# PSUM hand-over waits on the tensor engine in a software-pipelined GroupNorm and windowed-attention kernel with hand-written semaphores

A Trainium2 kernel in raw Bass, reviewed for correctness before it was run.

## The reference

~~~python
import numpy as np
import jax
import jax.numpy as jnp
def _softmax(x, axis=-1):
    return jax.nn.softmax(x, axis=axis)
def _gelu(x):
    return jax.nn.gelu(x, approximate=True)
def _silu(x):
    return jax.nn.silu(x)
def _sigmoid(x):
    return jax.nn.sigmoid(x)
def _layernorm(x, axis=-1, eps=1e-5):
    m = jnp.mean(x, axis=axis, keepdims=True)
    v = jnp.var(x, axis=axis, keepdims=True)
    return (x - m) / jnp.sqrt(v + eps)
def _scatter_add(tgt, idx, src, axis=0):
    return tgt.at[idx].add(src)
def _segment_sum(src, seg, n):
    return jax.ops.segment_sum(src, seg, n)
kernel_name = 'mk_conv_preact_d1_conv_nhwc32_7d4a07'
def setup_inputs(seed: int = 0):
    np.random.seed(seed)
    _w = jnp.asarray
    def _rec_inputs():
        import jax
        import jax.numpy as jnp
        _gk = jax.random.key(seed)
        x = -0.0001333 + 0.9999 * jax.random.normal(jax.random.fold_in(_gk, 1), (128, 224, 32, 32), jnp.float32)
        return x
    x = _rec_inputs()
    def _L0_conv_setup():
        import jax, jax.numpy as jnp
        import numpy as np
        WS = 8
        HEADS = 8
        def _forward(x, Wq, Wk, Wv, Wo, bo, pos_emb, scale):
            b, c, H, W = x.shape
            nh, nw = (H // WS, W // WS)
            n = nh * nw
            m = WS * WS
            inner = Wq.shape[1]
            d = inner // HEADS
            xh = x.transpose(0, 2, 3, 1)
            q = xh @ Wq
            k = xh @ Wk
            v = xh @ Wv
            def win(t):
                t = t.reshape(b, nh, WS, nw, WS, inner)
                t = t.transpose(0, 1, 3, 2, 4, 5).reshape(b, n, m, inner)
                t = t.transpose(0, 2, 1, 3)
                t = t.reshape(b, m, n, HEADS, d).transpose(0, 1, 3, 2, 4)
                return t
            q2, k2, v2 = (win(q), win(k), win(v))
            q2 = q2 * scale
            sim = jnp.einsum('bmhid,bmhjd->bmhij', q2, k2) + pos_emb
            attn = jax.nn.softmax(sim, axis=-1)
            o = jnp.einsum('bmhij,bmhjd->bmhid', attn, v2)
            o = o.transpose(0, 1, 3, 2, 4).reshape(b, m, n, inner)
            o = o.transpose(0, 2, 1, 3)
            o = o @ Wo + bo
            o = o.reshape(b, nh, nw, WS, WS, c).transpose(0, 1, 3, 2, 4, 5)
            o = o.reshape(b, H, W, c)
            return o.transpose(0, 3, 1, 2)
        key = jax.random.key(seed)
        ks = jax.random.split(key, 8)
        b, dim, H, W = (128, 224, 32, 32)
        inner = 224
        n_win = H // WS * (W // WS)
        return {'x': jax.random.normal(ks[0], (b, dim, H, W), dtype=jnp.float32), 'Wq': jax.random.normal(ks[1], (dim, inner), dtype=jnp.float32) * 0.02, 'Wk': jax.random.normal(ks[2], (dim, inner), dtype=jnp.float32) * 0.02, 'Wv': jax.random.normal(ks[3], (dim, inner), dtype=jnp.float32) * 0.02, 'Wo': jax.random.normal(ks[4], (inner, dim), dtype=jnp.float32) * 0.02, 'bo': jax.random.normal(ks[5], (dim,), dtype=jnp.float32) * 0.02, 'pos_emb': jax.random.normal(ks[6], (1, 1, HEADS, n_win, n_win), dtype=jnp.float32), 'scale': jnp.ones((1,), dtype=jnp.float32)}
    _L0_conv_all = _L0_conv_setup()
    _L0_conv_in = {k: v for k, v in _L0_conv_all.items() if k in ('Wq', 'Wk', 'Wv', 'Wo', 'bo', 'pos_emb', 'scale', )}
    del _L0_conv_all
    return {
        "x": x,
        "L0_conv_Wq": _L0_conv_in["Wq"],
        "L0_conv_Wk": _L0_conv_in["Wk"],
        "L0_conv_Wv": _L0_conv_in["Wv"],
        "L0_conv_Wo": _L0_conv_in["Wo"],
        "L0_conv_bo": _L0_conv_in["bo"],
        "L0_conv_pos_emb": _L0_conv_in["pos_emb"],
        "L0_conv_scale": _L0_conv_in["scale"],
    }
def reference(x, L0_conv_Wq, L0_conv_Wk, L0_conv_Wv, L0_conv_Wo, L0_conv_bo, L0_conv_pos_emb, L0_conv_scale):
    import jax
    import jax.numpy as jnp
    def _L0_conv_ref(x, Wq, Wk, Wv, Wo, bo, pos_emb, scale):
        import jax, jax.numpy as jnp
        import numpy as np
        WS = 8
        HEADS = 8
        def _forward(x, Wq, Wk, Wv, Wo, bo, pos_emb, scale):
            b, c, H, W = x.shape
            nh, nw = (H // WS, W // WS)
            n = nh * nw
            m = WS * WS
            inner = Wq.shape[1]
            d = inner // HEADS
            xh = x.transpose(0, 2, 3, 1)
            q = xh @ Wq
            k = xh @ Wk
            v = xh @ Wv
            def win(t):
                t = t.reshape(b, nh, WS, nw, WS, inner)
                t = t.transpose(0, 1, 3, 2, 4, 5).reshape(b, n, m, inner)
                t = t.transpose(0, 2, 1, 3)
                t = t.reshape(b, m, n, HEADS, d).transpose(0, 1, 3, 2, 4)
                return t
            q2, k2, v2 = (win(q), win(k), win(v))
            q2 = q2 * scale
            sim = jnp.einsum('bmhid,bmhjd->bmhij', q2, k2) + pos_emb
            attn = jax.nn.softmax(sim, axis=-1)
            o = jnp.einsum('bmhij,bmhjd->bmhid', attn, v2)
            o = o.transpose(0, 1, 3, 2, 4).reshape(b, m, n, inner)
            o = o.transpose(0, 2, 1, 3)
            o = o @ Wo + bo
            o = o.reshape(b, nh, nw, WS, WS, c).transpose(0, 1, 3, 2, 4, 5)
            o = o.reshape(b, H, W, c)
            return o.transpose(0, 3, 1, 2)
        return _forward(x, Wq, Wk, Wv, Wo, bo, pos_emb, scale)
    def _gn(v, G=16, eps=1e-5):
        B_, H_, W_, C_ = v.shape
        g = v.reshape(B_, H_, W_, G, C_ // G)
        m = jnp.mean(g, axis=(1, 2, 4), keepdims=True)
        s = jnp.var(g, axis=(1, 2, 4), keepdims=True)
        return ((g - m) / jnp.sqrt(s + eps)).reshape(v.shape)
    def _ln_c(v, eps=1e-6):
        m = jnp.mean(v, axis=-1, keepdims=True)
        s = jnp.var(v, axis=-1, keepdims=True)
        return (v - m) / jnp.sqrt(s + eps)
    def _ln_t(v, eps=1e-5):
        m = jnp.mean(v, axis=-1, keepdims=True)
        s = jnp.var(v, axis=-1, keepdims=True)
        return (v - m) / jnp.sqrt(s + eps)
    def _to_tokens(v):
        B_, H_, W_, C_ = v.shape
        return v.reshape(B_, H_ * W_, C_)
    def _from_tokens(t, like):
        return t.reshape(like.shape)
    x = x + _L0_conv_ref(_gn(x), L0_conv_Wq, L0_conv_Wk, L0_conv_Wv, L0_conv_Wo, L0_conv_bo, L0_conv_pos_emb, L0_conv_scale)
    return x
_drawn_inputs = setup_inputs
def setup_inputs(seed=0):
    import zlib
    import numpy as np
    out = dict(_drawn_inputs(seed))
    spreads = {}
    factors = {'L0_conv_Wq': 4.301, 'L0_conv_Wk': 4.295, 'L0_conv_pos_emb': 2.827}
    for name, (base, spread) in spreads.items():
        noise = np.random.default_rng([zlib.crc32(name.encode()), seed]).standard_normal(out[name].shape)
        drawn = base * np.exp(spread * noise) if base else spread * noise
        out[name] = jnp.asarray(drawn.astype(out[name].dtype))
    for name, factor in factors.items():
        out[name] = (out[name] * factor).astype(out[name].dtype)
    return out
~~~

## The kernel before

This version failed with a data race:

~~~text
PsumBankConflict: PSUM bank conflict (core 0): DVE READ(ps_vo) and the earlier PE WRITE(ps_vo) both use PSUM bank 1, partitions 0-31, and nothing orders them: the earlier instruction is PE instruction #26 and engine DVE is only synchronized with PE instructions through #19. Two engines may not access one 2048-byte PSUM bank within the same 32-partition quadrant at the same time, reads included and whether or not their bytes overlap (here partitions 0-111 on PE and 0-127 on DVE): the bank is one single-ported RAM per partition and the hardware does not arbitrate. On trn2 the NEFF runs to completion and NRT reports TRAINIUM_NC_ERROR_TYPE_PSUM_COLLISION (NRT_EXEC_COMPLETED_WITH_ERR, code 1004), a colliding read can return corrupted data and a colliding Activation or DVE write is mostly dropped; measured for every pairing of a PE write, an Activation read or write and a DVE read or write in one block, clean across quadrants and across banks. Order the two with a semaphore wait, or put them on different banks. (neuron-cc's scheduler fences such pairs, in a pass concourse does not run; Tile serializes the accesses to each PSUM bank.)
Prior Instruction I-218 :  PE Matmult wait:S[summed_x]>=4 out=[dt.float32@ps_vo_set:[[512, 112], [1, 32]]] in=[dt.float32@part_set:[[32, 112], [1, 32]], dt.float32@ones_set:[[112, 112], [1, 112]]] start_tensor_calc=True stop_tensor_calc=True tile_size=(128, 128) tile_position=(0, 0)  update:S[totals]++1
[cut]
~~~

~~~python
from contextlib import ExitStack
import concourse.bass as bass
from concourse import mybir
from concourse.alu_op_type import AluOpType as ALU
ACT = mybir.ActivationFunctionType
AX = mybir.AxisListType
F32 = mybir.dt.float32
F32R = mybir.dt.float32r
I32 = mybir.dt.int32
B, C, HH, WW = 128, 224, 32, 32
WS = 8
NW = HH // WS
TOK = HH * WW
CH, CP = 2, C // 2
HEADS = 8
D = C // HEADS
DP = 32
HG = 2
HPG = HEADS // HG
WIN = NW * NW
PAIRS = 4
TILE = 128
T2 = 2
STEPS = B * TOK // (T2 * TILE)
HALVES = STEPS // 2
HTOK = TOK // 2
G = 16
GROUP_N = C * HH * (WW // G)
EPS = 1e-5
MASK = -1e30
UNIT = T2 * HG * PAIRS
XBUFS = 4
LOAD_LEAD, RSUM_LEAD, SQ_LEAD, RSQ_LEAD, STAT_LEAD = 9, 8, 7, 6, 5
NORM_LEAD, SPLIT_LEAD, PROJ_LEAD = 4, 3, 2
OUT_LAG, FINAL_LAG, STORE_LAG = 2, 3, 6
PERIOD = 4 * XBUFS
FIRST = -LOAD_LEAD
LOOP_AT = 4
ROUNDS = (STEPS - 4 * 3 - LOOP_AT) // PERIOD
LOOP_END = LOOP_AT + ROUNDS * PERIOD
LAST = STEPS + STORE_LAG - 2
def build(nc, x, wq, wk, wv, wo, bo, pos, scale, out):
    ctx = ExitStack()
    with ctx:
        def sb(name, shape, dt=F32):
            return ctx.enter_context(nc.sbuf_tensor(name, shape, dt))
        def sem(name):
            return ctx.enter_context(nc.semaphore(name))
        x_sb = sb("x_sb", [CP, XBUFS, CH, TOK])
        sq = sb("sq", [CP, CH, TOK])
        part = sb("part", [CP, 2 * G])
        st = sb("st", [CP, 2 * G])
        var = sb("var", [CP, G])
        mean_w = sb("mean_w", [CP, WW])
        guess = sb("guess", [CP, G], I32)
        rstd = sb("rstd", [CP, G])
        half_var = sb("half_var", [CP, G])
        three_halves = sb("three_halves", [CP, G])
        newton = sb("newton", [CP, G])
        rstd_t = sb("rstd_t", [CP, TILE])
        xc = sb("xc", [CP, CH, HTOK])
        xn = sb("xn", [CP, CH, HTOK])
        xhi = sb("xhi", [CP, 2, CH, HTOK], F32R)
        xlo = sb("xlo", [CP, 2, CH, HTOK], F32R)
        q_bd = sb("q_bd", [128, 2, HG, HTOK // 32, HPG, 32])
        k_sb = sb("k_sb", [128, 2, HG, HTOK])
        v_sb = sb("v_sb", [128, 4, T2, HG * 128])
        sc = sb("sc", [128, 2, UNIT * 32])
        mx = sb("mx", [128, 2, UNIT])
        sm = sb("sm", [128, 2, UNIT])
        rs = sb("rs", [128, 2, UNIT])
        pt = sb("pt", [128, 2, T2 * HG, 128])
        o_f = sb("o_f", [128, 2, T2 * HG, TILE])
        ohi = sb("ohi", [128, 2, T2 * HG, TILE], F32R)
        olo = sb("olo", [128, 2, T2 * HG, TILE], F32R)
        wqk_f = sb("wqk_f", [CP, CH, 2 * 256])
        wqk = sb("wqk", [CP, 2, CH, 2 * 256], F32R)
        wv_f = sb("wv_f", [CP, CH, 256])
        wv_s = sb("wv_s", [CP, 2, CH, 256], F32R)
        wo_f = sb("wo_f", [128, HG, C])
        wo_s = sb("wo_s", [128, 2, HG, C], F32R)
        bo_sb = sb("bo_sb", [CP, CH])
        scale_sb = sb("scale_sb", [128, 1])
        pos_f = sb("pos_f", [128, HG, 32])
        pos_sb = sb("pos_sb", [128, HG, PAIRS, 32])
        ones = sb("ones", [CP, CP])
        ident = sb("ident", [128, 128])
        ps_qk = ctx.enter_context(nc.psum_tensor("ps_qk", [128, 512], F32))
        ps_vo = ctx.enter_context(nc.psum_tensor("ps_vo", [128, 512], F32))
        ps_s = ctx.enter_context(nc.psum_tensor("ps_s", [128, 512], F32))
        ps_t = ctx.enter_context(nc.psum_tensor("ps_t", [128, 512], F32))
        ps_pv = ctx.enter_context(nc.psum_tensor("ps_pv", [128, PAIRS, 512], F32))
        x_loaded = [sem(f"x_loaded{s}") for s in range(XBUFS)]
        y_stored = [sem(f"y_stored{s}") for s in range(XBUFS)]
        weights_loaded = sem("weights_loaded")
        zeroed = sem("zeroed")
        pos_ready = sem("pos_ready")
        ident_zero = sem("ident_zero")
        ident_ready = sem("ident_ready")
        w_hi = sem("w_hi")
        w_lo = sem("w_lo")
        summed_x = sem("summed_x")
        squared = sem("squared")
        totals = sem("totals")
        stats = sem("stats")
        refined = sem("refined")
        rstd_ready = sem("rstd_ready")
        centred = sem("centred")
        normed = sem("normed")
        x_hi = sem("x_hi")
        x_lo = sem("x_lo")
        qk_done = sem("qk_done")
        qk_kept = sem("qk_kept")
        v_done = sem("v_done")
        v_kept = sem("v_kept")
        scored = sem("scored")
        biased = sem("biased")
        maxed = sem("maxed")
        shifted = sem("shifted")
        exped = sem("exped")
        row_sum = sem("row_sum")
        inverted = sem("inverted")
        probs = sem("probs")
        transposed = sem("transposed")
        pt_kept = sem("pt_kept")
        pv_done = sem("pv_done")
        o_kept = sem("o_kept")
        o_hi = sem("o_hi")
        o_lo = sem("o_lo")
        projected = sem("projected")
        final = sem("final")
        STAT_OPS = 8
        NEWTON = 3
        ROOT_OPS = 4 * NEWTON
        def wait(eng, s, n, i, per_round):
            if isinstance(i, int):
                if n > 0:
                    eng.wait_ge(s, n)
            else:
                assert n > 0
                eng.wait_ge(s, n + i * per_round)
        def rounds(eng, step):
            for t in range(FIRST, LOOP_AT):
                step(t, 0)
            with eng.Fori(0, ROUNDS) as i:
                for t in range(LOOP_AT, LOOP_AT + PERIOD):
                    step(t, i)
            for t in range(LOOP_END, LAST + 1):
                step(t, 0)
        def per_step(eng, s, g, i, each=1):
            wait(eng, s, each * (g + 1), i, each * PERIOD)
        def per_half(eng, s, h, i, each=1):
            wait(eng, s, each * (h + 1), i, each * PERIOD // 2)
        def per_image(eng, s, b, i, each=1):
            wait(eng, s, each * (b + 1), i, each * PERIOD // 4)
        def image_at(t, lead):
            b, r = divmod(t + lead, 4)
            return b if r == 0 and 0 <= b < B else None
        def half_at(t, lead):
            h, r = divmod(t + lead, 2)
            return h if r == 0 and 0 <= h < HALVES else None
        def is_step(g):
            return 0 <= g < STEPS
        block = ctx.enter_context(nc.Block())
        @block.sync
        def _(sp):
            sp.wait_ge(zeroed, 4)
            n_w = 0
            def load_weights(dst, src):
                sp.dma_start(dst, src).then_inc(weights_loaded, 16)
            for kind, w in ((0, wq), (1, wk)):
                for ch in range(CH):
                    load_weights(wqk_f[:, ch, kind * 256:kind * 256 + 256].rearrange("p (h d) -> p h d", d=DP)[:, :, 0:D],
                                 w[ch * CP:(ch + 1) * CP, :].rearrange("p (h d) -> p h d", d=D))
                    n_w += 1
            for ch in range(CH):
                load_weights(wv_f[:, ch, :].rearrange("p (h d) -> p h d", d=DP)[:, :, 0:D],
                             wv[ch * CP:(ch + 1) * CP, :].rearrange("p (h d) -> p h d", d=D))
                n_w += 1
            for hg in range(HG):
                for h in range(HPG):
                    row = (hg * HPG + h) * D
                    load_weights(wo_f[h * DP:h * DP + D, hg, :], wo[row:row + D, :])
                    n_w += 1
                for h in range(HPG):
                    for a in range(2):
                        p0 = h * 32 + a * WIN
                        load_weights(pos_f[p0:p0 + WIN, hg, a * WIN:(a + 1) * WIN], pos[0, 0, hg * HPG + h])
                        n_w += 1
            sp.dma_start(bo_sb[:, :], bo.rearrange("(ch p) -> p ch", p=CP),
                         allow_slow_non_contiguous=True).then_inc(weights_loaded, 16)
            load_weights(scale_sb[:, :], scale.partition_broadcast(128))
            assert n_w + 2 == N_WEIGHTS
            def step(t, i):
                b = image_at(t, -STORE_LAG)
                if b is not None:
                    per_step(sp, final, 4 * b + 3, i)
                    sp.dma_start(out[b + i * XBUFS].rearrange("(ch p) y z -> p ch (y z)", p=CP) if isinstance(i, int)
                                 else out[bass.ds(b + i * XBUFS, 1)].rearrange("o (ch p) y z -> p (o ch) (y z)", p=CP),
                                 x_sb[:, b % XBUFS]).then_inc(y_stored[b % XBUFS], 16)
                b = image_at(t, LOAD_LEAD)
                if b is not None:
                    wait(sp, y_stored[b % XBUFS], 16 * (b // XBUFS), i, 16)
                    sp.dma_start(x_sb[:, b % XBUFS],
                                 x[b + i * XBUFS].rearrange("(ch p) y z -> p ch (y z)", p=CP) if isinstance(i, int)
                                 else x[bass.ds(b + i * XBUFS, 1)].rearrange("o (ch p) y z -> p (o ch) (y z)", p=CP)
                                 ).then_inc(x_loaded[b % XBUFS], 16)
            rounds(sp, step)
            for s in range(XBUFS):
                sp.wait_ge(y_stored[s], 16 * (B // XBUFS))
        @block.tensor
        def _(pe):
            def split_product(dst, w_parts, x_parts, chunks):
                n = 0
                for a, c in ((0, 0), (0, 1), (1, 0)):
                    for ch in range(chunks):
                        last = nc.tensor.matmul(dst, w_parts(a, ch), x_parts(c, ch),
                                                start=(n == 0), stop=(n == 3 * chunks - 1))
                        n += 1
                return last
            x_parts = (xhi, xlo)
            o_parts = (ohi, olo)
            def project_qk(u, j, i):
                h, hg = divmod(u, 2)
                if hg == 0 and j == 0:
                    per_half(pe, x_hi, h, i)
                    per_half(pe, x_lo, h, i)
                n = 2 * u + j
                wait(pe, qk_kept, n, i, 2 * PERIOD)
                c0 = (j * HG + hg) * 128
                split_product(ps_qk[:, :], lambda a, ch: wqk[:, a, ch, c0:c0 + 128],
                              lambda c, ch: x_parts[c][:, h % 2, ch, :], CH).then_inc(qk_done, 1)
            def project_v(g, i):
                h = g // 2
                per_step(pe, final, g - PROJ_LEAD - FINAL_LAG, i)
                b = image_at(g - PROJ_LEAD, STAT_LEAD)
                if b is not None:
                    wait(pe, stats, STAT_OPS * b + 1, i, STAT_OPS * XBUFS)
                for t2 in range(T2):
                    tok = (g % 2) * 256 + t2 * TILE
                    last = split_product(ps_vo[:, t2 * 256:t2 * 256 + 256],
                                         lambda a, ch: x_parts[a][:, h % 2, ch, tok:tok + TILE],
                                         lambda c, ch: wv_s[:, c, ch, :], CH)
                last.then_inc(v_done, 1)
            def step(t, i):
                if is_step(t):
                    if t % 2 == 0:
                        per_half(pe, qk_kept, t // 2, i, 4)
                    per_step(pe, biased, t - 1, i)
                    for t2 in range(T2):
                        for hg in range(HG):
                            for pr in range(PAIRS):
                                m0 = (t % 2) * 16 + t2 * 8 + pr * 2
                                col = ((t2 * HG + hg) * PAIRS + pr) * 32
                                last = nc.tensor.matmul(
                                    ps_s[:, col:col + 32],
                                    q_bd[:, (t // 2) % 2, hg, m0 // 2].rearrange("p h i -> p (h i)"),
                                    k_sb[:, (t // 2) % 2, hg, m0 * WIN:m0 * WIN + 32], start=True, stop=True)
                    last.then_inc(scored, 1)
                if is_step(t - 1):
                    g = t - 1
                    per_step(pe, probs, g, i)
                    per_step(pe, pt_kept, g - 1, i)
                    for u in range(T2 * HG):
                        last = nc.tensor.transpose(ps_t[:, u * 128:(u + 1) * 128],
                                                   sc[:, g % 2, u * 128:(u + 1) * 128], ident[:, :])
                    last.then_inc(transposed, 1)
                b = image_at(t, STAT_LEAD)
                if b is not None:
                    per_image(pe, summed_x, b, i, 2)
                    per_step(pe, final, t - FINAL_LAG, i)
                    nc.tensor.matmul(ps_vo[0:CP, 0:2 * G], ones[:, :], part[:, :],
                                     start=True, stop=True).then_inc(totals, 1)
                u = t + PROJ_LEAD
                if is_step(u):
                    project_qk(u, 0, i)
                    project_v(u, i)
                if is_step(t - 1):
                    g = t - 1
                    per_step(pe, pt_kept, g, i)
                    per_step(pe, v_kept, g, i)
                    per_step(pe, o_kept, g - 1, i)
                    for un in range(T2 * HG):
                        t2, hg = divmod(un, HG)
                        for pr in range(PAIRS):
                            last = nc.tensor.matmul(ps_pv[:, pr, un * 128:(un + 1) * 128],
                                                    v_sb[pr * 32:pr * 32 + 32, g % 4, t2, hg * 128:(hg + 1) * 128],
                                                    pt[pr * 32:pr * 32 + 32, g % 2, un, :], start=True, stop=True)
                    last.then_inc(pv_done, 1)
                if is_step(u):
                    project_qk(u, 1, i)
                g = t - OUT_LAG
                if is_step(g):
                    per_step(pe, o_hi, g, i)
                    per_step(pe, o_lo, g, i)
                    last_v = min(t + PROJ_LEAD, STEPS - 1)
                    per_step(pe, v_kept, last_v, i)
                    if not is_step(u):
                        per_step(pe, final, g - 1, i)
                    for ch in range(CH):
                        last = split_product(ps_vo[0:CP, ch * 256:ch * 256 + 256],
                                             lambda a, hg: wo_s[:, a, hg, ch * CP:(ch + 1) * CP],
                                             lambda c, hg: o_parts[c][:, g % 2, hg::HG, :], HG)
                    last.then_inc(projected, 1)
            pe.wait_ge(ident_ready, 1)
            pe.wait_ge(zeroed, 7)
            pe.wait_ge(w_hi, 3)
            pe.wait_ge(w_lo, 3)
            rounds(pe, step)
        @block.scalar
        def _(act):
            act.wait_ge(weights_loaded, 16 * N_WEIGHTS)
            for hi, full in ((wqk, wqk_f), (wv_s, wv_f), (wo_s, wo_f)):
                nc.scalar.activation(hi[:, 0], full[:, :, :], ACT.Copy).then_inc(w_hi, 1)
            def keep_qk(u, j, i):
                h, hg = divmod(u, 2)
                wait(act, qk_done, 2 * u + j + 1, i, 2 * PERIOD)
                if j == 0 and hg == 0:
                    per_step(act, scored, 2 * h - 3, i)
                if j == 0:
                    for hd in range(HPG):
                        p = slice(hd * DP, hd * DP + DP)
                        last = nc.scalar.activation(q_bd[p, h % 2, hg, :, hd, :],
                                                    ps_qk[p, :].rearrange("p (m i) -> p m i", i=32),
                                                    ACT.Copy, scale=scale_sb[p, :])
                else:
                    last = nc.scalar.activation(k_sb[:, h % 2, hg, :], ps_qk[:, :], ACT.Copy)
                last.then_inc(qk_kept, 1)
            def step(t, i):
                if is_step(t - 1):
                    g = t - 1
                    per_step(act, transposed, g, i)
                    per_step(act, pv_done, g - 2, i)
                    nc.scalar.activation(pt[:, g % 2], ps_t[:, :].rearrange("p (u c) -> p u c", c=128),
                                         ACT.Copy).then_inc(pt_kept, 1)
                u = t + PROJ_LEAD
                if is_step(u):
                    keep_qk(u, 0, i)
                if is_step(t):
                    per_step(act, shifted, t, i)
                    nc.scalar.activation(sc[:, t % 2], sc[:, t % 2], ACT.Exp).then_inc(exped, 1)
                h = half_at(t, SPLIT_LEAD)
                if h is not None:
                    per_half(act, normed, h, i)
                    per_half(act, qk_done, h - 2, i, 4)
                    per_step(act, v_done, 2 * (h - 2) + 1, i)
                    nc.scalar.activation(xhi[:, h % 2], xn[:, :, :], ACT.Copy).then_inc(x_hi, 1)
                b = image_at(t, SQ_LEAD)
                if b is not None:
                    wait(act, x_loaded[b % XBUFS], 16 * (b // XBUFS + 1), i, 16)
                    per_image(act, summed_x, b - 1, i, 2)
                    nc.scalar.activation(sq[:, :, :], x_sb[:, b % XBUFS], ACT.Square).then_inc(squared, 1)
                if is_step(t - 1):
                    g = t - 1
                    per_step(act, pv_done, g, i)
                    per_step(act, projected, g - 2, i)
                    for hd in range(HPG):
                        p = slice(hd * DP, hd * DP + DP)
                        last = nc.scalar.activation(
                            o_f[p, g % 2].rearrange("p u (pr i) -> p u pr i", i=32),
                            ps_pv[p, :, :].rearrange("p pr (u h i) -> p u pr h i", u=T2 * HG, h=HPG)[:, :, :, hd, :],
                            ACT.Copy)
                    last.then_inc(o_kept, 1)
                if is_step(u):
                    keep_qk(u, 1, i)
            act.wait_ge(zeroed, 7)
            rounds(act, step)
        @block.vector
        def _(dve):
            nc.vector.memset(wqk_f[:, :, :], 0.0).then_inc(zeroed, 1)
            nc.vector.memset(wv_f[:, :, :], 0.0).then_inc(zeroed, 1)
            nc.vector.memset(wo_f[:, :, :], 0.0).then_inc(zeroed, 1)
            nc.vector.memset(pos_f[:, :, :], MASK).then_inc(zeroed, 1)
            nc.vector.memset(ones[:, :], 1.0).then_inc(zeroed, 1)
            nc.vector.memset(three_halves[:, :], 1.5).then_inc(zeroed, 1)
            nc.vector.memset(q_bd[:, :, :, :, :, :].rearrange("p a b c d e -> p (a b c d e)"), 0.0).then_inc(zeroed, 1)
            dve.wait_ge(w_hi, 3)
            dve.wait_ge(weights_loaded, 16 * N_WEIGHTS)
            nc.vector.tensor_copy(pos_sb[:, :, :, :], pos_f[:, :, :].unsqueeze(2).broadcast_to((128, HG, PAIRS, 32))).then_inc(pos_ready, 1)
            dve.wait_ge(pos_ready, 1)
            for parts, full in ((wqk, wqk_f), (wv_s, wv_f), (wo_s, wo_f)):
                nc.vector.tensor_tensor(parts[:, 1], full[:, :, :], parts[:, 0], ALU.subtract).then_inc(w_lo, 1)
            def stat_op(b, i, n, make):
                wait(dve, stats, STAT_OPS * b + n, i, STAT_OPS * XBUFS)
                make().then_inc(stats, 1)
            def stat_ops(b, i):
                mean, msq = st[:, 0:G], st[:, G:2 * G]
                two = (CP, G, WW // G)
                yield lambda: nc.vector.tensor_scalar(st[:, :], ps_vo[0:CP, 0:2 * G], 1.0 / GROUP_N, None, ALU.mult)
                yield lambda: nc.vector.tensor_copy(mean_w[:, :].rearrange("p (g w) -> p g w", g=G),
                                                    mean.unsqueeze(2).broadcast_to(two))
                yield lambda: nc.vector.scalar_tensor_tensor(var[:, :], mean, -1.0, mean, ALU.mult, ALU.mult)
                yield lambda: nc.vector.tensor_tensor(var[:, :], var[:, :], msq, ALU.add)
                yield lambda: nc.vector.tensor_scalar(var[:, :], var[:, :], 0.0, EPS, ALU.max, ALU.add)
                yield lambda: nc.vector.tensor_scalar(half_var[:, :], var[:, :], 0.5, None, ALU.mult)
                yield lambda: nc.vector.tensor_scalar(guess[:, :], var[:, :].bitcast(I32), 1, None, ALU.logical_shift_right)
                yield lambda: nc.vector.tensor_scalar(guess[:, :], guess[:, :], -1.0, float(0x5F3759DF), ALU.mult, ALU.add)
            def step(t, i):
                g = t - FINAL_LAG
                if is_step(g):
                    b = g // 4
                    per_step(dve, projected, g, i)
                    for ch in range(CH):
                        xs = x_sb[:, b % XBUFS, ch].rearrange("p (nh r nw c) -> p r nh nw c", nh=NW, r=WS, nw=NW)
                        for t2 in range(T2):
                            xr = xs[:, (g % 4) * T2 + t2]
                            c0 = ch * 256 + t2 * TILE
                            last = nc.vector.scalar_tensor_tensor(
                                xr, ps_vo[0:CP, c0:c0 + TILE].rearrange("p (c nh nw) -> p nh nw c", c=WS, nh=NW),
                                bo_sb[:, ch:ch + 1], xr, ALU.add, ALU.add)
                    last.then_inc(final, 1)
                todo = []
                bs = image_at(t, STAT_LEAD)
                if bs is not None:
                    todo = [lambda n=n, m=m: stat_op(bs, i, n, m) for n, m in enumerate(stat_ops(bs, i))]
                    per_image(dve, totals, bs, i)
                    per_half(dve, normed, 2 * bs - 1, i)
                    per_image(dve, rstd_ready, bs - 1, i)
                    todo.pop(0)()
                if is_step(t):
                    per_step(dve, scored, t, i)
                    nc.vector.tensor_tensor(
                        sc[:, t % 2].rearrange("p (t2 c) -> p t2 c", t2=T2),
                        ps_s[:, :].rearrange("p (t2 c) -> p t2 c", t2=T2),
                        pos_sb[:, :, :, :].rearrange("p hg pr c -> p (hg pr c)").unsqueeze(1).broadcast_to((128, T2, HG * PAIRS * 32)),
                        ALU.add).then_inc(biased, 1)
                if todo:
                    todo.pop(0)()
                rows = sc[:, t % 2].rearrange("p (u c) -> p u c", c=32)
                if is_step(t):
                    per_step(dve, biased, t, i)
                    nc.vector.reduce_max(mx[:, t % 2], rows, axis=AX.X).then_inc(maxed, 1)
                if todo:
                    todo.pop(0)()
                g = t - OUT_LAG
                if is_step(g):
                    per_step(dve, o_kept, g, i)
                    per_step(dve, projected, g - 2, i)
                    nc.vector.tensor_copy(ohi[:, g % 2], o_f[:, g % 2]).then_inc(o_hi, 1)
                if todo:
                    todo.pop(0)()
                if is_step(t):
                    per_step(dve, maxed, t, i)
                    nc.vector.tensor_tensor(rows, rows, mx[:, t % 2].unsqueeze(2).broadcast_to((128, UNIT, 32)),
                                            ALU.subtract).then_inc(shifted, 1)
                while todo:
                    todo.pop(0)()
                h = half_at(t, NORM_LEAD)
                if h is not None:
                    b, hh = divmod(h, 2)
                    per_image(dve, stats, b, i, STAT_OPS)
                    if hh == 0:
                        wait(dve, x_loaded[b % XBUFS], 16 * (b // XBUFS + 1), i, 16)
                    per_half(dve, normed, h - 1, i)
                    for ch in range(CH):
                        nc.vector.tensor_tensor(
                            xc[:, ch, :].rearrange("p (r nh w) -> p nh r w", nh=NW, w=WW),
                            x_sb[:, b % XBUFS, ch].rearrange("p (nh r w) -> p nh r w", nh=NW, r=WS)[:, :, hh * 4:hh * 4 + 4, :],
                            mean_w[:, :].unsqueeze(1).unsqueeze(1).broadcast_to((CP, NW, WS // 2, WW)),
                            ALU.subtract).then_inc(centred, 1)
                    per_half(dve, x_hi, h - 1, i)
                    per_half(dve, x_lo, h - 1, i)
                    per_half(dve, centred, h, i, CH)
                    per_image(dve, rstd_ready, b, i)
                    nc.vector.tensor_tensor(
                        xn[:, :, :].rearrange("p ch (r c n) -> p (ch r) c n", c=WS, n=WIN),
                        xc[:, :, :].rearrange("p ch (r n c) -> p (ch r) c n", c=WS, n=WIN),
                        rstd_t[:, :].rearrange("p (c n) -> p c n", n=WIN).unsqueeze(1).broadcast_to((CP, CH * WS // 2, WS, WIN)),
                        ALU.mult).then_inc(normed, 1)
                by_group = "p (y g w) -> p g y w"
                b = image_at(t, RSUM_LEAD)
                if b is not None:
                    wait(dve, x_loaded[b % XBUFS], 16 * (b // XBUFS + 1), i, 16)
                    per_image(dve, totals, b - 1, i)
                    nc.vector.tensor_reduce(part[:, 0:G], x_sb[:, b % XBUFS].rearrange("p ch n -> p (ch n)")
                                            .rearrange(by_group, g=G, w=WW // G),
                                            AX.XY, ALU.add).then_inc(summed_x, 1)
                b = image_at(t, RSQ_LEAD)
                if b is not None:
                    per_image(dve, squared, b, i)
                    nc.vector.tensor_reduce(part[:, G:2 * G], sq[:, :, :].rearrange("p ch n -> p (ch n)")
                                            .rearrange(by_group, g=G, w=WW // G),
                                            AX.XY, ALU.add).then_inc(summed_x, 1)
                u = t + PROJ_LEAD
                if is_step(u):
                    per_step(dve, v_done, u, i)
                    per_step(dve, pv_done, u - 4, i)
                    nc.vector.tensor_copy(v_sb[:, u % 4], ps_vo[:, :].rearrange("p (t c) -> p t c", t=T2)).then_inc(v_kept, 1)
                if is_step(t):
                    per_step(dve, exped, t, i)
                    nc.vector.reduce_sum(sm[:, t % 2], rows, axis=AX.X).then_inc(row_sum, 1)
                    per_step(dve, row_sum, t, i)
                    nc.vector.reciprocal(rs[:, t % 2], sm[:, t % 2]).then_inc(inverted, 1)
            rounds(dve, step)
        @block.gpsimd
        def _(pool):
            nc.gpsimd.memset(ident[:, :], 0.0).then_inc(ident_zero, 1)
            pool.wait_ge(ident_zero, 1)
            nc.gpsimd.affine_select(out=ident[:, :], in_=ident[:, :], compare_op=ALU.not_equal, fill=1.0,
                                    base=0, pattern=[[-1, 128]], channel_multiplier=1).then_inc(ident_ready, 1)
            def root(b, i):
                per_image(pool, stats, b, i, STAT_OPS)
                per_half(pool, normed, 2 * b - 1, i)
                n = 0
                y = guess[:, :].bitcast(F32)
                for k in range(NEWTON):
                    for make in (lambda: nc.gpsimd.tensor_tensor(newton[:, :], y, y, ALU.mult),
                                 lambda: nc.gpsimd.tensor_tensor(newton[:, :], newton[:, :], half_var[:, :], ALU.mult),
                                 lambda: nc.gpsimd.tensor_tensor(newton[:, :], three_halves[:, :], newton[:, :], ALU.subtract),
                                 lambda: nc.gpsimd.tensor_tensor(rstd[:, :], y, newton[:, :], ALU.mult)):
                        wait(pool, refined, ROOT_OPS * b + n, i, ROOT_OPS * XBUFS)
                        make().then_inc(refined, 1)
                        n += 1
                    y = rstd[:, :]
                per_image(pool, refined, b, i, ROOT_OPS)
                c2 = WS // 2
                by_token = (CP, c2, 2 * NW, NW)
                nc.gpsimd.tensor_tensor(
                    rstd_t[:, :].rearrange("p (c x nw) -> p c x nw", c=c2, nw=NW),
                    rstd[:, :].rearrange("p (nw c) -> p c nw", c=c2).unsqueeze(2).broadcast_to(by_token),
                    ones[:, 0:1].unsqueeze(1).unsqueeze(1).broadcast_to(by_token), ALU.mult).then_inc(rstd_ready, 1)
            def step(t, i):
                g = t - OUT_LAG
                if is_step(g):
                    per_step(pool, o_hi, g, i)
                    per_step(pool, projected, g - 2, i)
                    nc.gpsimd.tensor_tensor(olo[:, g % 2], o_f[:, g % 2], ohi[:, g % 2],
                                            ALU.subtract).then_inc(o_lo, 1)
                h = half_at(t, SPLIT_LEAD)
                if h is not None:
                    per_half(pool, x_hi, h, i)
                    nc.gpsimd.tensor_tensor(xlo[:, h % 2], xn[:, :, :], xhi[:, h % 2],
                                            ALU.subtract).then_inc(x_lo, 1)
                b = image_at(t, STAT_LEAD)
                if b is not None:
                    root(b, i)
                if is_step(t):
                    per_step(pool, inverted, t, i)
                    rows = sc[:, t % 2].rearrange("p (u c) -> p u c", c=32)
                    nc.gpsimd.tensor_tensor(rows, rows, rs[:, t % 2].unsqueeze(2).broadcast_to((128, UNIT, 32)),
                                            ALU.mult).then_inc(probs, 1)
            pool.wait_ge(zeroed, 7)
            rounds(pool, step)
N_WEIGHTS = 2 * CH + CH + HG * (HPG + 2 * HPG) + 2
_INS = ["x", "L0_conv_Wq", "L0_conv_Wk", "L0_conv_Wv", "L0_conv_Wo", "L0_conv_bo", "L0_conv_pos_emb", "L0_conv_scale"]
def kernel(**inputs):
    import numpy as np
    import concourse.bacc as bacc
    from concourse.bass_utils import run_bass_kernel_spmd
    nc = bacc.Bacc("TRN2", target_bir_lowering=False, num_devices=1)
    arrays, args = {}, []
    for name in _INS:
        a = np.ascontiguousarray(inputs[name])
        arrays[f"in_{name}"] = a
        args.append(nc.dram_tensor(f"in_{name}", a.shape, F32, kind="ExternalInput").ap())
    out = nc.dram_tensor("out_y", (B, C, HH, WW), F32, kind="ExternalOutput").ap()
    build(nc, *args, out)
    r = run_bass_kernel_spmd(nc, [arrays], core_ids=[0])
    return r.results[0]["out_y"]
~~~

## The change

One PSUM bank, `ps_vo`, serves in turn the GroupNorm totals, the V projection and the output projection, and the vector engine drains each result. The change makes the tensor engine wait on `v_kept` for step `t + PROJ_LEAD - 1` before it issues the totals matmul. The previous V tile has then left the bank before the totals overwrite it. The rest of the pipeline is unchanged.

~~~diff
--- before.py
+++ after.py
@@ -268,8 +268,9 @@
                 b = image_at(t, STAT_LEAD)
                 if b is not None:
                     per_image(pe, summed_x, b, i, 2)
                     per_step(pe, final, t - FINAL_LAG, i)
+                    per_step(pe, v_kept, t + PROJ_LEAD - 1, i)
                     nc.tensor.matmul(ps_vo[0:CP, 0:2 * G], ones[:, :], part[:, :],
                                      start=True, stop=True).then_inc(totals, 1)
                 u = t + PROJ_LEAD
                 if is_step(u):
~~~

## The check

The check is the build for the chip, then a run in the instruction-level simulator with its race detector on. The run must end, and the outputs must be finite and agree with the reference within bounds. The ways it can end:

A. it passes
B. a data race: two accesses to the same memory (SBUF, PSUM or DRAM) that nothing orders, a PSUM bank conflict among them
C. a semaphore race: a wait that different increments can meet, or an increment or clear that is not ordered with a wait and can change what the wait sees
D. deadlock or hang: instructions wait on each other for ever, whether the build finds the cycle, the simulator stops, or the run times out
E. NaN or inf turns up in an output or on the way
F. wrong values: finite, but they differ from the reference by more than the check allows
G. a read of memory that was never written or still holds another tile's data, or an access out of bounds
H. the build refuses the kernel: no space, an operand or instruction that the hardware rules do not allow, or a check of the builder such as low-precision accumulation
I. the chip stops the program with an error

## The review, before the run

**The new wait.** `image_at(t, STAT_LEAD)` fires at t = -5, -1, 3, …, 503.
- At t = -5 the count is 1 - 4 = -3, so no wait is emitted, and no V tile exists yet.
- At t = -1 it is `v_kept >= 1`. DVE raises that at its step -2 after `v_done >= 1`, which PE raised at its own step -2. There is no cycle.
- In the loop n is positive, so the assert in `wait` holds and the per-round stride is `PERIOD`.
- At t = 503 the count is 505, below the 512 increments.

From t = 3 on, the wait is already implied by the output projection of step t-1, which waits on `v_kept` for `last_v` = t+1. The reported pair, totals of image 1 against the copy of V tile 0, is now ordered.

**Other users of `ps_vo`.**
- Totals after `final`: `per_step(pe, final, t - FINAL_LAG, i)` covers the last output projection. Safe.
- V projection after totals: `project_v` waits for `STAT_OPS * b + 1`, so the first stat op has read the totals. Safe.
- Output projection after V: it waits on `v_kept` for `last_v`. Safe.
- Tail: `if not is_step(u)` adds the `final` wait that `project_v` would have made. Safe.

**V projection after the previous V copy.** `project_v(g)` has no `v_kept` wait of its own. It waits only on `final` for g - 5 and, every fourth step, on `stats`. Whether the copy of tile g-1 is ordered before it must come from elsewhere.
- t = -1, tile 1 over tile 0: the new wait covers it, and `stats >= 9` does too.
- t = 1, tile 3 over tile 2: PE first waits for `probs` of step 0. Pool raises it after `inverted`, which DVE issues after its `v_kept` of tile 2. Ordered, and the same chain holds afterwards.
- t = 0, tile 2 over tile 1: neither route exists.
  - `is_step(t - 1)` is false, so there is no `probs` wait.
  - `image_at(0, 5)` is None, so there is no totals or `stats` wait.
  - `final` for -3 gives n = -2, so nothing is emitted.
  - No output projection has run yet, since g = -3 at step -1.

PE's waits at t = 0 before `project_v(2)` are `qk_kept >= 4`, `x_hi >= 2` and `x_lo >= 2`. ACT raises `qk_kept` and `x_hi` in its step -1, where the newest DVE work that it has itself waited for is `normed >= 2`; anything newer it knows only through PE. DVE issued that in step -2, before even the copy of tile 0. Pool raises `x_lo` before `root(1)`, so it adds nothing newer.

PE's newest direct knowledge of DVE is `stats >= 9`, the first stat op of step -1. The copy of tile 1 is later in that same DVE step, after seven more stat ops. PE's matmuls for tile 2 and DVE's read of tile 1 therefore touch the same bank and bytes with no semaphore between them.

In time the copy probably finishes first, because PE is held up by ACT's copies. The earlier report, however, counts synchronized instructions ("only synchronized with PE instructions through #19"), so timing luck should not hide the pair. By that count, tile 1's last matmul is PE #44 and tile 2 starts at #73.

**Checked and found safe.**
- `ps_qk`: each product waits `qk_kept` for n.
- `ps_s`: waits `biased` for t-1.
- `ps_t`: waits `pt_kept` for g-1.
- `ps_pv`: waits `o_kept` for g-1.
- `xn`: waits `x_hi` and `x_lo` of the previous half.
- `part`: rewritten only after `totals` of the previous image.
- `v_sb`: four slots, freed by `pv_done` for u-4.

No shape, dtype or arithmetic changed. The build already accepted this program, and the edit adds one ordinary wait.

The least trusted place is `project_v(2)` at t = 0. The missing order is `v_kept` of g-1 inside `project_v`, of which the new wait covers only the steps that carry totals.

A 6%, B 89%, C 1%, D 1%, E 0.5%, F 1%, G 0.5%, H 0.5%, I 0.5%.

Forecast: B.

## The result

The version failed with a data race.

~~~text
PsumBankConflict: PSUM bank conflict (core 0): PE WRITE(ps_vo) and the earlier DVE READ(ps_vo) both use PSUM bank 1, partitions 0-31, and nothing orders them: the earlier instruction is DVE instruction #39 and engine PE is only synchronized with DVE instructions through #31. Two engines may not access one 2048-byte PSUM bank within the same 32-partition quadrant at the same time, reads included and whether or not their bytes overlap (here partitions 0-127 on DVE and 0-127 on PE): the bank is one single-ported RAM per partition and the hardware does not arbitrate. On trn2 the NEFF runs to completion and NRT reports TRAINIUM_NC_ERROR_TYPE_PSUM_COLLISION (NRT_EXEC_COMPLETED_WITH_ERR, code 1004), a colliding read can return corrupted data and a colliding Activation or DVE write is mostly dropped; measured for every pairing of a PE write, an Activation read or write and a DVE read or write in one block, clean across quadrants and across banks. Order the two with a semaphore wait, or put them on different banks. (neuron-cc's scheduler fences such pairs, in a pass concourse does not run; Tile serializes the accesses to each PSUM bank.)
Prior Instruction I-3986 : DVE TensorCopy wait:S[v_done]>=2 out=[dt.float32@v_sb_set+512:[[2048, 128], [1, 512]]] in=[dt.float32@ps_vo_set:[[512, 128], [1, 512]]]  update:S[v_kept]++1
Current Instruction I-273 :  PE Matmult out=[dt.float32@ps_vo_set:[[512, 128], [1, 256]]] in=[dt.float32r@wv_s_set:[[1024, 112], [1, 256]], dt.float32r@xhi_set+1024:[[2048, 112], [1, 128]]] start_tensor_calc=True stop_tensor_calc=False tile_size=(128, 128) tile_position=(0, 0) 
~~~

## The repair

A later version passed the same check. Against the failing version:

~~~diff
--- before.py
+++ after.py
@@ -232,7 +232,10 @@
                               lambda c, ch: x_parts[c][:, h % 2, ch, :], CH).then_inc(qk_done, 1)
             def project_v(g, i):
                 h = g // 2
-                per_step(pe, final, g - PROJ_LEAD - FINAL_LAG, i)
+                if is_step(g - PROJ_LEAD - FINAL_LAG):
+                    per_step(pe, final, g - PROJ_LEAD - FINAL_LAG, i)
+                else:
+                    per_step(pe, v_kept, g - 1, i)
                 b = image_at(g - PROJ_LEAD, STAT_LEAD)
                 if b is not None:
                     wait(pe, stats, STAT_OPS * b + 1, i, STAT_OPS * XBUFS)
~~~

## Why

**The fault.** `project_v` overwrites `ps_vo`, which the vector engine empties with the copy that raises `v_kept`. Its only waits are `per_step(pe, final, g - PROJ_LEAD - FINAL_LAG, i)` and, on steps with statistics, `stats`. Neither waits on `v_kept`. From g = 5 on, `final` still gives the order through DVE's program order: DVE raises the count for step t-3 at the head of its step t, after it has copied tile g-1 at step t-1. For g below 5 the `final` count is zero or negative, so `wait` emits nothing.

**Which trip.** The current instruction reads `xhi_set+1024`. One half of `xhi` is `CH * HTOK` = 1024 elements, so this is h = 1 at token 0. It is the first matmul of `project_v(2)`, at t = 0. The prior instruction waits for `v_done` 2 and writes `v_sb_set+512`, which is slot 1: the copy of tile 1, at DVE's t = -1.

**The two DVE numbers.**
- Setup is 11 instructions: seven memsets, `pos_sb`, three subtractions.
- t = -8 and t = -6 add one reduction each, giving #12 and #13.
- t = -5 adds eight stat operations, #14 to #21.
- t = -4 adds three for the first half and one reduction, to #25.
- t = -2 adds three for the second half, one reduction, and the copy of tile 0, #30.
- t = -1 adds eight stat operations, #31 to #38, and then the copy of tile 1, #39.

`project_v(1)` waited for `STAT_OPS * b + 1` = 9, and the ninth stat operation is #31. That is the message's "only synchronized with DVE instructions through #31".

Nothing at t = 0 moves PE further. There is no totals matmul, no `probs` wait because `is_step(t - 1)` is false, and no `final` wait. The `qk_kept`, `x_hi` and `x_lo` waits bring nothing newer: the latest DVE work that ACT or Pool has itself waited for by then is `normed >= 2`, which is #28.

**The change under review.** Its `v_kept` wait stands before the totals matmul. It orders the totals of t = -1 after DVE #30, and the earlier report does not return. There are no totals at t = 0, so it cannot reach this pair.

**The repair.** The `else` branch, `per_step(pe, v_kept, g - 1, i)`, removes the fault. For g = 2 PE waits for `v_kept >= 2`, which the completion of #39 itself raises. This cures the race, because the reading instruction now releases the bank. DVE's copy waits for `v_done >= 2`, raised by PE at t = -1, and nothing before it on DVE waits for PE's t = 0, so no cycle arises.

The `if` branch keeps the old `final` wait and changes nothing for g of 5 or more. For g = 0 the new count is zero. By the code, g = 1 was already covered by the totals wait and by `stats`. For g = 3 and 4, `probs` of step t-1 already covers it: Pool raises that after `inverted`, and DVE issues the reciprocal after its V copy. Only g = 2 needed the new wait.

From g = 5 on, the kept `final` wait orders the copy of tile g-1 through DVE's program order, and the `probs` chain and the output projection's `v_kept` wait cover it too. The passing run reported no race there.

**Not settled.** A wait for g = 2 alone, or an unconditional `v_kept` wait, was not run. Whether the two accesses would have overlapped in time is not shown.

## On a chip

It would do harm if the two met: the Trainium skill's page on PSUM says a TensorE write and a VectorE read in one bank and quadrant raise a collision error (status 1004) and can give the reader wrong data, and an early write would also replace V tile 1 before it is kept. In the code PE first has to wait for ScalarE's copies at t = 0, so the copy may usually finish in time; no run shown measures that.

## The review in hindsight

The review was right about both the letter and the place. The deciding step was to ask what orders `project_v(g)` after the copy of tile g-1 and to answer it separately for each prologue trip, instead of stopping once the edited line held. At t = 0 it found that every candidate wait drops out or carries older knowledge, and it named `stats >= 9` as the newest thing PE knows of DVE. The tool's #31 is exactly that stat operation, and #39 is the eighth instruction after it, as "after seven more stat ops" says.

Its PE count (tile 2 starting at #73) follows the numbering of the earlier report. It also kept the likely timing apart from the ordering, and did not let the former decide. One point was missed without changing the forecast: from g = 5 on the order need not "come from elsewhere", because the `final` wait gives it through DVE's program order. The DVE numbers could also have been counted as the PE ones were.

## What to carry to other kernels

When a wait is added to cure one bank conflict, list every writer of that bank and ask of each what orders it after the last reader. Do this trip by trip through the prologue, where lagged counts are zero or negative and the waits that carry the steady state are not emitted. Prefer a wait on the semaphore that the reader itself raises: order that arrives through a chain of other engines can be missing on a single trip.
